# A change to a kernel

A Trainium2 kernel in raw Bass. Each change is traced through the code before it is run; then its result is given, and at the end why.

## The inputs

From the reference program:

~~~python
kernel_name = 'mk_decoder_postln_d1_seqx_r4_4f60dd'
~~~

The reference program's inputs, by name, type and shape:

~~~text
x: float32 [4, 512, 256]
ctx_1024: float32 [4, 512, 256]
L0_attn_q_w: float32 [256, 256]
L0_attn_k_w: float32 [256, 256]
L0_attn_v_w: float32 [256, 256]
L0_attn_b_w: float32 [4, 256]
L0_attn_convq_w: float32 [256, 4]
L0_attn_convk_w: float32 [256, 4]
L0_attn_convv_w: float32 [256, 4]
L0_attn_fir_s: float32 [4, 64, 3]
L0_attn_fir_l: float32 [4, 64, 31]
L0_attn_fir_wd: float32 [4, 64, 64]
L0_attn_g1_w: float32 [512, 316]
L0_attn_g1_b: float32 [512]
L0_attn_g2_w: float32 [20, 512]
L0_attn_g2_b: float32 [20]
L0_attn_value_bias: float32 [4]
L0_attn_log_temp: float32 [4]
L0_attn_floor_logit: float32 [4]
L0_attn_onorm_w: float32 [64]
L0_attn_o_w: float32 [256, 256]
L0_xattn_Wq: float32 [256, 256]
L0_xattn_bq: float32 [256]
L0_xattn_Wk: float32 [256, 256]
L0_xattn_bk: float32 [256]
L0_xattn_Wv: float32 [256, 256]
L0_xattn_bv: float32 [256]
L0_xattn_Wo: float32 [256, 256]
L0_xattn_bo: float32 [256]
L0_ffn_w_gate: int32 [768, 256]
L0_ffn_w_up: int32 [768, 256]
L0_ffn_w_down: int32 [256, 768]
~~~

## The kernel

This version passes the check below. Parts that the changes do not touch are left out, as marked.

~~~python
from contextlib import ExitStack
import numpy as np
import concourse.bass as bass
from concourse import mybir
F32 = mybir.dt.float32
I32 = mybir.dt.int32
BF16 = mybir.dt.bfloat16
ALU = mybir.AluOpType
ACT = mybir.ActivationFunctionType
AX = mybir.AxisListType
P = 128
B, L, D = 4, 512, 256
H, DK = 4, 64
KT = D // P
TT = L // P
# ... lines 16 to 19 left out
GH = 2 * D
NG = 5
HID = 768
MF = HID // P
XH, XD = 16, 16
TOPK = 6
PIECE = 8
NPIECE = D // PIECE
# ... lines 28 to 33 stand in the diff
    c["ident"] = np.eye(P)
    row, col = i[:, None] % DK, i[None, :] % DK
# ... lines 36 to 40 left out
    lev = np.zeros((P, LEVELS - 1, DK // 2))
    for k in range(1, LEVELS):
# ... lines 43 to 49 stand in the diff
    c["select"] = sel
    t = np.arange(HALF)
    f = np.arange(P)
    dft, inv = np.zeros((HALF, 4, P)), np.zeros((P, 4, HALF))
# ... lines 54 to 59 left out
    c["dft"] = dft.reshape(2, P, 4 * P).transpose(1, 0, 2).reshape(P, -1)
    c["idft"] = inv.reshape(P, -1)
    z = np.ones((P, 2, XH)); z[0, 0] = 0.0
    c["not_dc"] = z.reshape(P, -1)
    c["is_dc"] = (1.0 - z).reshape(P, -1)
# ... lines 65 to 71 stand in the diff
    def at(self, rnd, k):
        return rnd * self.n + (self.base + k)
    def two_before(self, rnd):
        return rnd * self.n + (self.base - self.n)
def carve(arena, sizes, at=0):
# ... lines 77 to 110 left out
def layer(nc, dr, out):
    ctx = ExitStack()
    with ctx:
        def sb(name, shape, dt=F32):
            return ctx.enter_context(nc.sbuf_tensor(name, shape, dt))
        def signals(stage, names, free, pair=False):
            return {n: Signal(nc.alloc_semaphore(name=f"{n}_{stage}"), k, (k * pair + 1) if n in free else 0)
# ... lines 118 to 120 left out
        banks = ctx.enter_context(nc.psum_tensor("bank", [P, 8, 512], F32))
        bank = [banks[:, i, :] for i in range(8)]
# ... lines 123 to 125 left out
        arena = sb("arena", [P, 30624])
        v_tiles = v_win[:, :, :].rearrange("p (t two) c -> p t two c", two=2)
        const_shapes = {n: a.shape[1] for n, a in shape_constants().items() if n not in LATE_CONST}
        const = {n: sb("c_" + n, [P, w]) for n, w in const_shapes.items()}
# ... lines 130 to 140 stand in the diff
        wg = as_bf16(late["wg"])
        wd = ffn[0].bitcast(BF16)[:, 0:MF * D].rearrange("p (k n) -> p k n", k=MF)
        stats = sb("stats", [P, BT, NG, 3, H])
        unused = sb("unused", [P, 2, DK])
        def stat_of(b, n, s):
# ... lines 146 to 159 stand in the diff
        xkv_b = sb("xkv_b", [1, 2 * D])
        xo_b = sb("xo_b", [P, D])
        g2_bias = sb("g2_bias", [P, NG * H])
        gate_par = sb("gate_par", [P, 3, H])
# ... lines 164 to 169 left out
        late_loaded = Signal(ctx.enter_context(nc.semaphore("late_loaded")), 0)
# ... lines 171 to 177 left out
        s1 = signals(1, {
# ... lines 179 to 184 left out
        with nc.Block() as block:
            @block.sync
            def _(sp):
                for n in free_1:
                    sp.sem_inc(s1[n].sem, s1[n].base)
                def load_xT(u, b):
                    sp.dma_start(A1[u]["xT"], dr["xT"][b].rearrange("(k p) t -> p k t", p=P))\
                        .then_inc(s1[f"xT_in{u}"].sem, 16)
                def load(dst, src):
                    sp.dma_start(dst, src).then_inc(loaded.sem, 16)
                    n_loads[0] += 1
                load_xT(0, 0)
                sp.dma_start(qkv_w[:], dr["qkv_wT"].rearrange("(k p) n -> p k n", p=P)).then_inc(first_loaded.sem, 16)
                sp.dma_start(conv_w[:], dr["conv_w"].rearrange("(m p) j -> p m j", p=P)).then_inc(first_loaded.sem, 16)
# ... lines 199 to 212 stand in the diff
                load(xq_b[:], dr["xq_b"].rearrange("(a n) -> a n", a=1))
                load(xkv_b[:], dr["xkv_b"].rearrange("(a n) -> a n", a=1))
                load(xo_b[:], dr["xo_b"].partition_broadcast(P))
                load(g2_bias[:], dr["g2_b"].partition_broadcast(P))
                load(gate_par[:, :, :].rearrange("p a h -> p (a h)"), dr["gate_par"].partition_broadcast(P))
                with sp.Fori(1, B // 2) as pair:
                    for u in range(2):
                        sp.wait_ge(s1["proj"].sem, s1["proj"].two_before(pair * 2 + u))
                        load_xT(u, pair * 2 + u)
            @block.tensor
            def _(pe):
                pair_bank = lambda u, m: bank[2 * u + m]
                def project(u, b):
                    pe.wait_ge(s1[f"xT_in{u}"].sem, s1[f"xT_in{u}"].at(pair, 16))
                    pe.wait_ge(s1["sh_out"].sem, s1["sh_out"].two_before(b))
                    for m in range(KT):
                        for k in range(KT):
                            i = nc.tensor.matmul(pair_bank(u, m)[:], qkv_w[:, k, (m + 4) * P:(m + 5) * P], A1[u]["xT"][:, k, :],
                                                 start=(k == 0), stop=(k == KT - 1))
                        i.then_inc(s1["proj"].sem, 1)
                def turn_v(u, b):
                    pe.wait_ge(s1["silu"].sem, s1["silu"].at(b, 2))
                    for w in range(4):
                        pe.wait_ge(s1["v_out"].sem, s1["v_out"].at(b - 1, w + 1))
# ... lines 237 to 241 left out
                        i.then_inc(s1["v_turned"].sem, 1)
                def turn_short(u, b):
                    pe.wait_ge(s1["sh_conv"].sem, s1["sh_conv"].at(b, 6))
                    for i2 in range(2):
                        for t in range(2):
                            for k in range(KT):
                                i = nc.tensor.transpose(pair_bank(u, i2)[:, t * D + k * P:t * D + (k + 1) * P],
# ... lines 249 to 255 stand in the diff
                    project(1, b1)
# ... lines 257 to 261 left out
            def _(act):
                a = nc.scalar.activation
                act.wait_ge(first_loaded.sem, 16 * 4)
                def taps_last(u, b):
                    for m in range(KT):
                        act.wait_ge(s1["proj"].sem, s1["proj"].at(b, m + 1))
                        a(A1[u]["acc"][:, m, :], bank[2 * u + m][:], ACT.Copy, scale=conv_w[:, m + 4, CONV_K - 1:CONV_K])\
                            .then_inc(s1["tap_last"].sem, 1)
                def silus(u, b):
                    for m in range(KT):
                        act.wait_ge(s1["conv"].sem, s1["conv"].at(b, 3 * m + 3))
# ... lines 273 to 278 left out
                def short_out(u, b):
                    for i2 in range(2):
                        act.wait_ge(s1["sh_turned"].sem, s1["sh_turned"].at(b, i2 + 1))
                        nc.scalar.copy(short[:, bass.ds(b * TT + 2 * i2, 2), :],
                                       bank[2 * u + i2][:].rearrange("p (t c) -> p t c", t=2)).then_inc(s1["sh_out"].sem, 1)
# ... lines 284 to 294 left out
                a(inv_temp[:], gate_par[:, 1, :], ACT.Exp, scale=-1.0).then_inc(ready.sem, 1)
                a(floor[:], gate_par[:, 2, :], ACT.Tanh, scale=0.5).then_inc(ready.sem, 1)
# ... lines 297 to 305 stand in the diff
                            if j == 1:
                                dve.wait_ge(s1["tap_last"].sem, s1["tap_last"].at(b, m + 1))
                            else:
                                dve.wait_ge(s1["conv"].sem, s1["conv"].at(b, 3 * m + j - 1))
                            tap_one(nc, A1[u]["acc"][:, m, :], bank[2 * u + m], m + 4, j).then_inc(s1["conv"].sem, 1)
                def short_conv(u, b):
                    dve.wait_ge(s1["silu"].sem, s1["silu"].at(b, 2))
                    for k in range(KT):
                        for j in range(FIR_S):
                            src = A1[u]["vT"][:, k, DK - j:DK - j + L]
                            w = short_w[:, k, FIR_S - 1 - j:FIR_S - j]
                            if j == 0:
                                dve.wait_ge(s1["sh_out"].sem, s1["sh_out"].two_before(b))
                                v.tensor_scalar(A1[u]["sh"][:, k, :], src, w, None, ALU.mult).then_inc(s1["sh_conv"].sem, 1)
                                continue
                            dve.wait_ge(s1["sh_conv"].sem, s1["sh_conv"].at(b, FIR_S * k + j))
# ... lines 322 to 331 left out
                v.tensor_copy(inv_temp5[:], over_last(inv_temp[:], NG)).then_inc(ready.sem, 1)
                v.tensor_scalar(floor[:], floor[:], 0.5, 0.5, ALU.mult, ALU.add).then_inc(ready.sem, 1)
                dve.wait_ge(ready.sem, 4)
                v.tensor_scalar(keep[:], floor[:], -4.0, 1.0, ALU.mult, ALU.add).then_inc(ready.sem, 1)
                g2b = g2_bias[:].rearrange("p (h g) -> p h g", g=NG)
                v.tensor_tensor(g2b[:, :, NG - 1], g2b[:, :, NG - 1], gate_par[:, 0, :], ALU.add).then_inc(ready.sem, 1)
            @block.gpsimd
            def _(pool):
                g = nc.gpsimd
# ... lines 341 to 346 stand in the diff
        filtered = arena[:, 0:WL].rearrange("p (f t c) -> p f t c", f=2, c=D)
        SHORT, DELTA, PLAIN, WIDE, LONG = range(NG)
        TOEP = 2 * DK * PIECE
        toep = [arena[:, WL + i * TOEP:WL + (i + 1) * TOEP].rearrange("p (f c) -> p f c", c=PIECE) for i in range(TOEP_BUFS)]
        A2 = carve(arena, {
            "xT": (KT, L), "kq": (2, 4, L), "k_tok": (2, TT, D), "v_sc": (TT, D),
            "above": (TT, 2, KT, DK), "cross": (TT, 2, KT, DK), "atT": (TT, 2, KT, P), "X": (TT, 2, KT, DK),
            "XT": (TT, 2, P), "Z": (2, 2, 4, DK // 2), "full": (TT, 2, KT, P),
            "S": (2, KT, P), "ss": (32,), "ks": (16,), "C": (16,), "root": (TT, H), "rn": (2, 2 * TT, H), "th": (16,),
            "v_piece": (2, PIECE, B * NJ), "fir_s": (4, DK)},
# ... lines 357 to 359 left out
        A2["sq"] = A2["XT"].rearrange("p t e c -> p (t e c)").rearrange("p (k c) -> p k c", k=KT)
        k_sq = A2["above"].rearrange("p t e k c -> p (t e k c)")
        kq_of = lambda b: A2["kq"][:, b % 2, :, :]
        kT_of, qT_of = (lambda b: kq_of(b)[:, 0:KT, :]), (lambda b: kq_of(b)[:, KT:2 * KT, :])
# ... lines 364 to 370 stand in the diff
            "x_turned": 10, "xt_out": 12, "end_mm": 6, "full_out": 6, "ks_mm": 3, "r_out": 3,
            "u_mm": 4, "u_out": 4, "s_mm": 3, "s_out": 3, "o_mm": 4, "o_out": 4, "early_sq": 32, "corner": 0,
            "v_copied": 1, "fir_mm": 1, "windows_out": 1, "turn_mm": 1, "fir_out": 1}, ())
        toep_in = [ctx.enter_context(nc.semaphore(f"toep_in{i}")) for i in range(TOEP_BUFS)]
# ... lines 375 to 380 stand in the diff
        zw_pair = lambda th: banks[:, zw_first[th]:zw_first[th] + 2, 0:P]
        turn_bank = lambda th: bank[6 + th]
# ... lines 383 to 395 left out
        with nc.Block() as block:
# ... lines 397 to 399 left out
                    sp.dma_start(A2["xT"], dr["xT"][b].rearrange("(k p) t -> p k t", p=P)).then_inc(s2["xT_in"].sem, 16)
# ... lines 401 to 413 left out
                sp.wait_ge(s2["beta_mm"].sem, 1)
# ... lines 415 to 419 left out
                        sp.wait_ge(s2["beta_mm"].sem, s2["beta_mm"].at(b + 1, 1))
# ... lines 421 to 424 left out
            def _(pe):
                mm = nc.tensor.matmul
                def narrow(dst, stationary, moving):
                    for c in (0, DK):
                        i = mm(dst[c:c + DK, :], stationary[:, c:c + DK], moving, start=True, stop=True)
                    return i
                def project(b, m):
                    if m == 0:
                        pe.wait_ge(s2["xT_in"].sem, s2["xT_in"].at(b, 16))
                    if m >= 2:
                        pe.wait_ge(s2["conv"].sem, s2["conv"].at(b, 3 * (m - 1)))
                    elif b:
                        pe.wait_ge(s2["attn_out"].sem, s2["attn_out"].at(b - 1, 4))
                    for k in range(KT):
                        i = mm(proj_bank(m)[:], qkv_w[:, k, m * P:(m + 1) * P], A2["xT"][:, k, :],
                               start=(k == 0), stop=(k == KT - 1))
# ... lines 441 to 451 stand in the diff
                    if n:
                        pe.wait_ge(s2["windows_out"].sem, n)
                    behind = n if first else n - 1
                    if behind > 0:
                        pe.wait_ge(s2["fir_out"].sem, behind)
                    for c in range(PIECE):
                        i = mm(bank[FIR_BANK][32 * (c % 4):32 * (c % 4) + 32, (c // 4) * P:(c // 4 + 1) * P],
                               A2["v_piece"][:, n % 2, c, :], toep[n % TOEP_BUFS][:, :, c], start=True, stop=True)
                    i.then_inc(s2["fir_mm"].sem, 1)
                    if not first:
                        to_tokens(n - 1)
# ... lines 463 to 471 left out
                def turn_k(b):
                    pe.wait_ge(s2["silu"].sem, s2["silu"].at(b, 2))
                    if b:
                        pe.wait_ge(s2["xt_out"].sem, s2["xt_out"].at(b - 1, 12))
                    for i2 in range(2):
                        for t in range(2):
                            for k in range(KT):
                                i = nc.tensor.transpose(turn_bank(i2)[:, t * D + k * P:t * D + (k + 1) * P],
                                                        kT_of(b)[:, k, (2 * i2 + t) * P:(2 * i2 + t + 1) * P], ident[:])
                        i.then_inc(s2["k_turned"].sem, 1)
                def q_norms(b):
                    pe.wait_ge(s2["squares"].sem, s2["squares"].at(b, 2))
# ... lines 484 to 492 stand in the diff
                        pe.wait_ge(s2["full_out"].sem, s2["full_out"].at(b - 1, 6))
# ... lines 494 to 498 left out
                def gram(b, th):
                    pe.wait_ge(s2["kT_out"].sem, s2["kT_out"].at(b, th + 1))
                    if th == 0:
                        pe.wait_ge(s2["ss_eps"].sem, s2["ss_eps"].at(b, 1))
# ... lines 503 to 521 left out
                        pe.wait_ge(s2["silu"].sem, s2["silu"].at(b, 4))
# ... lines 523 to 526 left out
                            pe.wait_ge(s2["beta_th"].sem, s2["beta_th"].at(b, 1))
# ... lines 528 to 602 left out
                def inverse(b, more):
# ... lines 604 to 616 left out
                    blocks_back(b, 1)
                    if more:
# ... lines 619 to 624 stand in the diff
                        i = mm(bank[KS_BANK][:, p * P:(p + 1) * P], kT_of(b)[:, p, t * P:(t + 1) * P], A2["S"][:, t % 2, p, :],
                               start=True, stop=True)
                    i.then_inc(s2["ks_mm"].sem, 1)
                def updates(b, t, more):
# ... lines 629 to 631 left out
                    else:
                        pe.wait_ge(s2["v_scaled"].sem, s2["v_scaled"].at(b, 1))
                        pe.wait_ge(s2["full_out"].sem, s2["full_out"].at(b, 6))
                        if more:
                            pe.wait_ge(s2["beta_th"].sem, s2["beta_th"].at(b + 1, 1))
# ... lines 637 to 665 left out
                def recurrence(b, more):
# ... lines 667 to 672 left out
                    if more:
                        pe.wait_ge(s2["conv"].sem, s2["conv"].at(b + 1, 12))
                    filter_piece(piece[0], first=True)
# ... lines 676 to 681 stand in the diff
                    filter_piece(piece[3])
# ... lines 683 to 700 left out
                    outputs(b, 3)
# ... lines 702 to 712 stand in the diff
                to_tokens(OPENING - 1)
# ... lines 714 to 720 left out
            def _(act):
# ... lines 722 to 729 left out
                def tap_last(b, m):
                    act.wait_ge(s2["proj"].sem, s2["proj"].at(b, m + 1))
                    a(kq_of(b)[:, m, :], proj_bank(m)[:], ACT.Copy, scale=conv_w[:, m, CONV_K - 1:CONV_K])\
                        .then_inc(s2["tap_last"].sem, 1)
                def silu(b, m):
                    act.wait_ge(s2["conv"].sem, s2["conv"].at(b, 3 * m + 3))
                    a(kq_of(b)[:, m, :], kq_of(b)[:, m, :], ACT.Silu).then_inc(s2["silu"].sem, 1)
                def filter_out(n, first=False):
# ... lines 738 to 740 left out
                    nc.scalar.copy(A2["fir_s"], bank[FIR_BANK][:, 0:D].rearrange("p (g t) -> p g t", g=4)[:, :, ::-1])\
                        .then_inc(s2["windows_out"].sem, 1)
                def tokens_out(n):
                    act.wait_ge(s2["turn_mm"].sem, n + 1)
# ... lines 745 to 753 stand in the diff
                        nc.scalar.copy(tok_of(b)[:, 2 * i2:2 * i2 + 2, :],
                                       turn_bank(i2)[:].rearrange("p (t c) -> p t c", t=2)).then_inc(s2["k_out"].sem, 1)
                def q_squares(b):
                    for m in range(KT):
                        act.wait_ge(s2["silu"].sem, s2["silu"].at(b, m + 3))
                        a(A2["sq"][:, m, :], qT_of(b)[:, m, :], ACT.Square).then_inc(s2["squares"].sem, 1)
# ... lines 760 to 769 left out
                def xt_out(b, k, th):
                    n = 2 * (k - 1) + th
                    act.wait_ge(s2["x_turned"].sem, s2["x_turned"].at(b, n + 1))
                    nc.scalar.copy(A2["XT"][:, 2 * th:2 * th + 2, :, :],
                                   turn_bank(th)[:].rearrange("p (t e c) -> p t e c", t=2, e=2)).then_inc(s2["xt_out"].sem, 1)
                def inverse(b, more):
                    for k in range(1, LEVELS):
# ... lines 777 to 780 left out
                        if more and k >= 3:
                            silu(b + 1, k - 3)
                        head_squares(b, 3 * (k - 1), 3)
                    for th in range(2):
                        act.wait_ge(s2["end_mm"].sem, s2["end_mm"].at(b, 2 * th + 2))
# ... lines 786 to 791 stand in the diff
                    nc.scalar.copy(A2["U"], bank[KS_BANK][:, D:2 * D]).then_inc(s2["u_out"].sem, 1)
# ... lines 793 to 821 left out
                for m in range(4):
# ... lines 823 to 828 stand in the diff
                q_squares(0)
                filter_out(0, first=True)
                for n in range(1, OPENING):
# ... lines 832 to 840 left out
            def _(dve):
                v = nc.vector
                def conv(b, m):
                    for j in range(1, CONV_K):
                        if j == 1:
                            dve.wait_ge(s2["tap_last"].sem, s2["tap_last"].at(b, m + 1))
                        else:
                            dve.wait_ge(s2["conv"].sem, s2["conv"].at(b, 3 * m + j - 1))
                        tap_one(nc, kq_of(b)[:, m, :], proj_bank(m), m, j).then_inc(s2["conv"].sem, 1)
                def k_squares(b):
                    dve.wait_ge(s2["k_out"].sem, s2["k_out"].at(b, 2))
                    flat = tok_of(b).rearrange("p t c -> p (t c)")
                    v.tensor_tensor(k_sq, flat, flat, ALU.mult).then_inc(s2["c_steps"].sem, 1)
# ... lines 854 to 857 left out
                def k_factors(b):
                    if b:
                        dve.wait_ge(s2["norms"].sem, s2["norms"].at(b - 1, 2))
                    dve.wait_ge(s2["beta_th"].sem, s2["beta_th"].at(b, 1))
                    v.tensor_scalar(A2["ss"][:, 16:32], A2["th"], 0.5, 0.5, ALU.mult, ALU.add).then_inc(s2["beta_out"].sem, 1)
                    dve.wait_ge(s2["c_steps"].sem, s2["c_steps"].at(b, 2))
                    v.tensor_scalar(A2["ks"], A2["ks"], 1e-6, None, ALU.add).then_inc(s2["c_steps"].sem, 1)
                    dve.wait_ge(s2["c_steps"].sem, s2["c_steps"].at(b, 3))
                    v.reciprocal(A2["ks"], A2["ks"]).then_inc(s2["c_steps"].sem, 1)
# ... lines 867 to 875 stand in the diff
                    v.tensor_tensor(kk, kk, over_last(A2["root"][:, 2 * i2:2 * i2 + 2, :].rearrange("p t h -> p (t h)"), DK),
                                    ALU.mult).then_inc(s2["k_scaled"].sem, 1)
                def gram_masks(b, th):
# ... lines 879 to 885 left out
                    v.tensor_tensor(x, diagonal, wide(const["level0"][:]), ALU.mult).then_inc(s2["x_out"].sem, 1)
                    dve.wait_ge(s2["x_out"].sem, s2["x_out"].at(b, 2 * th + 1))
                    x = x.rearrange("p t e c -> p (t e) c")
                    v.tensor_tensor(x, x, over_tiles(const["ident2"][:], 4), ALU.add).then_inc(s2["x_out"].sem, 1)
# ... lines 890 to 936 left out
                    v.tensor_tensor(A2["R"], A2["v_sc"][:, t, :], bank[KS_BANK][:, 0:D], ALU.subtract).then_inc(s2["r_out"].sem, 1)
                def state_out(b, t):
                    dve.wait_ge(s2["s_mm"].sem, s2["s_mm"].at(b, t + 1))
                    v.tensor_tensor(A2["S"][:, (t + 1) % 2, :, :], bank[S_BANK][:, 0:D].rearrange("p (k c) -> p k c", k=KT),
                                    over_tiles(const["blocks"][:], KT), ALU.mult).then_inc(s2["s_out"].sem, 1)
# ... lines 942 to 949 left out
                def recurrence(b, more):
# ... lines 951 to 955 left out
                    output_out(b, 0)
# ... lines 957 to 965 stand in the diff
                    rest(b, 2)
# ... lines 967 to 978 left out
                for m in range(4):
                    conv(0, m)
# ... lines 981 to 986 stand in the diff
                gram_masks(0, 0)
# ... lines 988 to 1005 left out
                    pool.wait_ge(s2["ss_eps"].sem, s2["ss_eps"].at(b, 1))
# ... lines 1007 to 1041 left out
                        copy_piece(piece[-1] + 2)
        A3 = []
# ... lines 1044 to 1050 stand in the diff
            a3["onT"] = a3["hdnT"][:, 0:KT, :]
            a3["pd"] = a3["sq_a"][:, 0:TT * D].rearrange("p (t c) -> p t c", t=TT)
            a3["on"], a3["xr"] = a3["pv"], a3["ps"]
            A3.append(a3)
        SEEN = (DELTA, WIDE, LONG)
# ... lines 1056 to 1062 stand in the diff
        def of_batch(b):
            return stats[:, b * TT:(b + 1) * TT, :, :, :]
        def squares_of(u, i):
            x = (A3[u]["sq_b"], A3[u]["sq_a"][:, 0:TT * D], A3[u]["sq_a"][:, TT * D:])[i]
# ... lines 1067 to 1069 left out
        with nc.Block() as block:
            @block.sync
            def _(sp):
                for n in free_3:
                    sp.sem_inc(s3[n].sem, s3[n].base)
                sp.dma_start(g1x_w, dr["g1x_wT"].rearrange("(k p) n -> p k n", p=P)).then_inc(g1x_in.sem, 16)
# ... lines 1076 to 1078 left out
                        sp.wait_ge(s3["hdn_mm"].sem, s3["hdn_mm"].two_before(b))
# ... lines 1080 to 1093 left out
            def _(pe):
# ... lines 1095 to 1100 left out
                        pe.wait_ge(s3["st_out"].sem, s3["st_out"].at(b, 0))
# ... lines 1102 to 1104 left out
                    i.then_inc(s3["st_turned"].sem, 1)
                def hidden(u, b, m):
# ... lines 1107 to 1109 left out
                    if m >= 2:
                        pe.wait_ge(s3["gelu"].sem, s3["gelu"].at(b, m - 1))
                    elif u:
                        pe.wait_ge(s3["gelu"].sem, s3["gelu"].at(b - 1, m + 3))
# ... lines 1114 to 1116 left out
                    if m == 0:
                        pe.wait_ge(s3["st_out"].sem, s3["st_out"].at(b, 1))
                    mm(bank[2 + m % 2][:], g1s_w[0:60, m * P:(m + 1) * P], A3[u]["statT"][0:60, :],
                       start=False, stop=True).then_inc(s3["hdn_mm"].sem, 1)
                def logits(u, b):
                    pe.wait_ge(s3["gelu"].sem, s3["gelu"].at(b, GH // P))
                    if u == 0:
# ... lines 1124 to 1134 stand in the diff
                    pe.wait_ge(s3["p_sd"].sem, s3["p_sd"].at(b, 2))
                    if u:
                        pe.wait_ge(s3["st_out"].sem, s3["st_out"].at(b, 1))
# ... lines 1138 to 1152 left out
                            i = nc.tensor.transpose(bank[2 + k][:, t * P:(t + 1) * P], A3[u]["on"][:, t, k * P:(k + 1) * P],
                                                    ident[:])
# ... lines 1155 to 1164 left out
                for pair in range(B // 2):
                    b0, b1 = pair * 2, pair * 2 + 1
                    statistics(0, b0)
                    for m in range(GH // P):
# ... lines 1169 to 1180 stand in the diff
                    turn_o(1, b1)
                    project(1, b1)
            @block.scalar
            def _(act):
# ... lines 1185 to 1192 left out
                def statistics_out(u, b):
                    act.wait_ge(s3["st_turned"].sem, s3["st_turned"].at(b, 1))
                    nc.scalar.copy(A3[u]["statT"][0:60, :], bank[0][0:60, :]).then_inc(s3["st_out"].sem, 1)
                def gelu(u, b, m):
# ... lines 1197 to 1202 stand in the diff
                def mix_squares(u, b):
                    for i2 in range(2):
                        act.wait_ge(s3["mix_mm"].sem, s3["mix_mm"].at(b, i2 + 1))
                        a(A3[u]["sq_b"][:, i2 * 2 * D:(i2 + 1) * 2 * D], mix_bank(u, i2)[:], ACT.Square)\
                            .then_inc(s3["mix_sq"].sem, 1)
                def turned_out(u, b):
                    for k in range(KT):
                        act.wait_ge(s3["o_turned"].sem, s3["o_turned"].at(b, k + 1))
                        a(A3[u]["onT"][:, k, :], bank[2 + k][:], ACT.Copy, scale=onorm[:, 0:1]).then_inc(s3["oT_out"].sem, 1)
                def round_(pair, first, more):
                    b0, b1 = pair * 2, pair * 2 + 1
                    statistics_out(0, b0)
                    for m in range(GH // P):
# ... lines 1216 to 1221 stand in the diff
                    exp(0, b0)
                    for m in range(GH // P):
# ... lines 1224 to 1229 stand in the diff
                    turned_out(0, b0)
                    turned_out(1, b1)
# ... lines 1232 to 1244 left out
            def _(dve):
                v = nc.vector
                def reduce_branch(u, b, i):
                    n = SEEN[i]
                    v.tensor_reduce(stat_of(b, n, 0), branch(n, b), AX.X, ALU.add).then_inc(s3["red"].sem, 1)
# ... lines 1250 to 1252 left out
                    v.tensor_reduce(stat_of(b, n, 1), squares_of(u, i), AX.X, ALU.add).then_inc(s3["sq_used"].sem, 1)
# ... lines 1254 to 1259 left out
                flat = lambda x: x.rearrange("p t h g -> p t (h g)")
                groups = lambda x: x.rearrange("p t h g -> p (t h) g")
# ... lines 1262 to 1268 stand in the diff
                                    ALU.mult).then_inc(s3["lg_pre"].sem, 1)
                    dve.wait_ge(s3["lg_pre"].sem, s3["lg_pre"].at(b, 2))
                    v.tensor_reduce(mx, groups(lg), AX.X, ALU.max).then_inc(s3["lg_pre"].sem, 1)
                    dve.wait_ge(s3["lg_pre"].sem, s3["lg_pre"].at(b, 3))
                    v.tensor_tensor(groups(lg), groups(lg), over_last(mx, NG), ALU.subtract).then_inc(s3["lg_pre"].sem, 1)
                def softmax_after(u, b):
                    lg, w, mx = A3[u]["lg"], A3[u]["w"], A3[u]["mx"].rearrange("p t h -> p (t h)")
                    dve.wait_ge(s3["lg_exp"].sem, s3["lg_exp"].at(b, 1))
                    v.tensor_reduce(mx, groups(lg), AX.X, ALU.add).then_inc(s3["lg_post"].sem, 1)
                    dve.wait_ge(s3["lg_post"].sem, s3["lg_post"].at(b, 1))
                    v.reciprocal(mx, mx).then_inc(s3["lg_post"].sem, 1)
                    dve.wait_ge(s3["lg_post"].sem, s3["lg_post"].at(b, 2))
                    v.tensor_tensor(A3[u]["mx"], A3[u]["mx"], over_tiles(keep[:], TT), ALU.mult).then_inc(s3["lg_post"].sem, 1)
                    dve.wait_ge(s3["lg_post"].sem, s3["lg_post"].at(b, 3))
                    v.tensor_tensor(groups(w), groups(lg), over_last(mx, NG), ALU.mult).then_inc(s3["lg_post"].sem, 1)
                    dve.wait_ge(s3["lg_post"].sem, s3["lg_post"].at(b, 4))
                    w4 = w[:, :, :, 0:NG - 1]
                    v.tensor_tensor(w4, w4, over_tiles(over_last(floor[:], NG - 1), TT), ALU.add)\
                        .then_inc(s3["lg_post"].sem, 1)
                def weigh(u, b):
                    dve.wait_ge(s3["lg_post"].sem, s3["lg_post"].at(b, 5))
# ... lines 1290 to 1305 left out
                        v.tensor_tensor(A3[u]["on"][:, 2 * i2:2 * i2 + 2, :].rearrange("p t (h c) -> p (t h) c", h=H),
                                        mix_bank(u, i2)[:].rearrange("p (g c) -> p g c", c=DK),
                                        over_last(A3[u]["rh"][:, i2 * 8:i2 * 8 + 8], DK), ALU.mult).then_inc(s3["o_norm"].sem, 1)
# ... lines 1309 to 1317 left out
                        dve.wait_ge(s3["st_turned"].sem, s3["st_turned"].at(b - 2, 1))
# ... lines 1319 to 1342 left out
            def _(pool):
                g = nc.gpsimd
                give_back(s2.values())
                heads = lambda x: x.rearrange("p t (h c) -> p t h c", h=H)
# ... lines 1347 to 1349 left out
                        pool.wait_ge(s3["lg_post"].sem, s3["lg_post"].at(b, 5))
# ... lines 1351 to 1387 left out
        with nc.Block() as block:
# ... lines 1389 to 1399 left out
            def _(pe):
# ... lines 1401 to 1422 left out
                def project_q(u, b):
# ... lines 1424 to 1428 left out
                    for f in range(4):
                        o = qf_bank(u, f // 2)[:, (f % 2) * D:(f % 2 + 1) * D]
                        for k in range(KT):
# ... lines 1432 to 1438 stand in the diff
                    pe.wait_ge(s4["cf_out"].sem, s4["cf_out"].at(b, 2))
# ... lines 1440 to 1443 left out
                    for f in range(4):
                        o = kvf_bank(u, f)[:]
                        for k in range(KT):
# ... lines 1447 to 1453 stand in the diff
                    if u == 0:
# ... lines 1455 to 1485 left out
                def project_o(u, b):
# ... lines 1487 to 1489 left out
                    for t in range(TT):
                        for k in range(KT):
                            i = mm(y4_bank(u, t // 2)[:, (t % 2) * D:(t % 2 + 1) * D], A4[u]["oT"][:, k, t * P:(t + 1) * P],
                                   xo_w[:, k, :], start=(k == 0), stop=(k == KT - 1))
# ... lines 1494 to 1500 stand in the diff
                    project_q(0, b0)
# ... lines 1502 to 1899 left out
def kernel(**inputs):
# ... lines 1901 to 1933 left out
    dr = {n: nc.dram_tensor("in_" + n, v.shape, mybir.dt.from_np(v.dtype), kind="ExternalInput").ap()
# ... lines 1935 to 1939 left out
~~~

## The check

Each version is built for the chip and then run in the instruction-level simulator with its race detector on. The run must end, and the outputs must be finite and agree with the reference within bounds. A version can fail by a data race, a semaphore race, a deadlock, NaN or inf, wrong values, a read of memory that it has not written, or a refusal by the build. The simulator fills memory that was never written with NaN and refuses most reads of bytes that still belong to an earlier tile.

## Change 1, to the kernel above

~~~diff
--- before.py
+++ after.py
@@ -28,6 +28,8 @@
 TOEP_BUFS = 4
 HALF = L // 2
 BIG = 3.0e38
+COLS = 32
+PADS = 8
 def shape_constants():
     i = np.arange(P)
     c = {}
@@ -43,7 +45,10 @@
         even = i[:DK][(i[:DK] >> k) % 2 == 0]
         lev[:, k - 1, :] = ((row >> k) % 2 == 1) & ((row >> (k + 1)) == (even[None, :] >> (k + 1)))
     c["levels"] = lev.reshape(P, -1)
-    c["heads"] = (i[:, None] // DK == np.arange(2)[None, :])
+    heads = np.zeros((P, KT, COLS))
+    for m in range(KT):
+        heads[i, m, 2 * m + i // DK] = 1.0
+    c["heads"] = heads
     sel = np.zeros((4, B, NJ, 2, 4, B, NJ // 2))
     for par in range(2):
         sel[:, :, par::2, par] = np.eye(4 * B * (NJ // 2)).reshape(4, B, NJ // 2, 4, B, NJ // 2)
@@ -65,7 +70,7 @@
     row = np.zeros((P, P)); row[0, 0] = L
     c["dc_row"] = row
     return {n: np.ascontiguousarray(a.astype(np.float32).reshape(P, -1)) for n, a in c.items()}
-LATE_CONST = ("dft", "idft")
+LATE_CONST = ("dft", "idft", "not_dc", "is_dc", "dc_row")
 class Signal:
     def __init__(self, sem, per_round, base=0):
         self.sem, self.n, self.base = sem, per_round, base
@@ -130,11 +135,10 @@
         ident = const["ident"]
         levels = const["levels"][:, :].rearrange("p (k c) -> p k c", k=LEVELS - 1)
         late = carve(v_win[:, :, :].rearrange("p t c -> p (t c)"), {
-            "dft": (2, 4 * P), "idft": (4, HALF), "xq_w": (KT, D), "xkv_w": (KT, 2 * D), "xo_w": (KT, D),
+            "dft": (2, 4 * P), "idft": (4, HALF), "not_dc": (2, XH), "is_dc": (2, XH), "dc_row": (1, P), "xq_w": (KT, D), "xkv_w": (KT, 2 * D), "xo_w": (KT, D),
             "ffn_int": (2, KT * HID), "wg": (KT * HID // 2,)})
         dft, idft, xq_w, xkv_w, xo_w = (late[n] for n in ("dft", "idft", "xq_w", "xkv_w", "xo_w"))
-        not_dc = const["not_dc"][:, :].rearrange("p (a h) -> p a h", a=2)
-        is_dc = const["is_dc"][:, :].rearrange("p (a h) -> p a h", a=2)
+        not_dc, is_dc, dc_row = (late[n] for n in ("not_dc", "is_dc", "dc_row"))
         qkv_w = sb("qkv_w", [P, KT, 3 * D])
         ffn = [late["ffn_int"][:, 0, :], late["ffn_int"][:, 1, :], qkv_w[:, :, :].rearrange("p k n -> p (k n)")]
         as_bf16 = lambda w: w.bitcast(BF16)[:, 0:KT * HID].rearrange("p (k n) -> p k n", k=KT)
@@ -146,14 +150,14 @@
             return stats[:, bass.ds(b * TT, TT), n, s, :]
         ffn_in = Signal(ctx.enter_context(nc.semaphore("ffn_in")), 0)
         ffn_ready = Signal(ctx.enter_context(nc.semaphore("ffn_ready")), 0)
-        beta_w = sb("beta_w", [P, KT, H])
+        beta_w = sb("beta_w", [P, KT, COLS])
         conv_w = sb("conv_w", [P, 6, CONV_K])
         short_w = sb("short_w", [P, KT, FIR_S])
         g1x_w = carve(arena, {"g1x_w": (KT, GH)}, at=29600)["g1x_w"]
         wu = as_bf16(g1x_w.rearrange("p k n -> p (k n)"))
         g1s_w = sb("g1s_w", [P, GH])
         g1_bias = sb("g1_bias", [P, GH // P])
-        g2_w = sb("g2_w", [P, GH // P, NG * H])
+        g2_w = sb("g2_w", [P, GH // P, COLS])
         onorm = sb("onorm", [P, 1])
         ow_w = sb("ow_w", [P, KT, D])
         xq_b = sb("xq_b", [1, D])
@@ -199,14 +203,14 @@
                 sp.dma_start(short_w[:], dr["fir_s"].rearrange("(k p) j -> p k j", p=P)).then_inc(first_loaded.sem, 16)
                 sp.dma_start(ident[:], dr["c_ident"]).then_inc(first_loaded.sem, 16)
                 load_xT(1, 1)
-                load(beta_w[:], dr["b_wT"].rearrange("(k p) n -> p k n", p=P))
                 for n in const:
                     if n != "ident":
                         load(const[n][:], dr["c_" + n])
-                sp.wait_ge(s1["pads"].sem, 7)
+                sp.wait_ge(s1["pads"].sem, PADS)
                 load(g1s_w[0:60, :], dr["g1s_wT"])
                 load(g1_bias[:], dr["g1_b"])
-                load(g2_w[:], dr["g2_wT"].rearrange("(k p) n -> p k n", p=P))
+                load(beta_w[:, :, 0:H], dr["b_wT"].rearrange("(k p) n -> p k n", p=P))
+                load(g2_w[:, :, 0:NG * H], dr["g2_wT"].rearrange("(k p) n -> p k n", p=P))
                 load(onorm[0:DK, :], dr["onorm"].rearrange("(p a) -> p a", a=1))
                 load(onorm[DK:P, :], dr["onorm"].rearrange("(p a) -> p a", a=1))
                 load(ow_w[:], dr["o_wT"].rearrange("(k p) n -> p k n", p=P))
@@ -249,7 +253,7 @@
                                                         A1[u]["sh"][:, k, (2 * i2 + t) * P:(2 * i2 + t + 1) * P], ident[:])
                         i.then_inc(s1["sh_turned"].sem, 1)
                 pe.wait_ge(first_loaded.sem, 16 * 4)
-                pe.wait_ge(s1["pads"].sem, 7)
+                pe.wait_ge(s1["pads"].sem, PADS)
                 with pe.Fori(0, B // 2) as pair:
                     b0, b1 = pair * 2, pair * 2 + 1
                     project(0, b0)
@@ -297,9 +301,8 @@
             @block.vector
             def _(dve):
                 v = nc.vector
-                v.memset(g1s_w[32:64, :], 0.0).then_inc(s1["pads"].sem, 1)
                 dve.wait_ge(first_loaded.sem, 16 * 4)
-                dve.wait_ge(s1["pads"].sem, 7)
+                dve.wait_ge(s1["pads"].sem, PADS)
                 def conv(u, b):
                     for m in range(KT):
                         for j in range(1, CONV_K):
@@ -341,6 +344,8 @@
                 for u in range(2):
                     g.memset(A1[u]["vT"][:, 0, 0:DK], 0.0).then_inc(s1["pads"].sem, 1)
                     g.memset(A1[u]["vT"][:, 1, 0:DK], 0.0).then_inc(s1["pads"].sem, 1)
+                g.memset(beta_w[:], 0.0).then_inc(s1["pads"].sem, 1)
+                g.memset(g2_w[:], 0.0).then_inc(s1["pads"].sem, 1)
                 g.memset(half_exp[:, 0, :], -0.5).then_inc(s1["pads"].sem, 1)
                 g.memset(half_exp[:, 1, :], 0.5).then_inc(s1["pads"].sem, 1)
         WL = B * NJ * D
@@ -364,7 +369,7 @@
         tok_of = lambda b: A2["k_tok"][:, b % 2, :, :]
         norms_of = lambda b, a: A2["rn"][:, b % 2, a * TT:(a + 1) * TT, :]
         s2 = signals(2, {
-            "xT_in": 16, "proj": 4, "tap_last": 4, "conv": 12, "silu": 4, "squares": 2, "beta_mm": 1, "ssq_mm": 1,
+            "xT_in": 16, "proj": 4, "tap_last": 4, "conv": 12, "silu": 4, "squares": 2, "beta_mm": 1, "beta_rows": 1, "beta_rows_out": 1, "ssq_mm": 1, "q_rows": 1, "q_rows_out": 1,
             "k_turned": 2, "k_out": 2, "beta_th": 1, "beta_out": 1, "ss_eps": 1, "norms": 2, "c_steps": 5,
             "k_scaled": 2, "k_back": 2, "kT_out": 2, "gram": 2, "cross_out": 2,
             "attn_mm": 2, "attn_out": 4, "v_scaled": 1, "z_mm": 10, "z_out": 10, "w_mm": 10, "x_out": 24,
@@ -375,6 +380,8 @@
         OPENING = 4
         PER_ROUND = (NPIECE - OPENING) // B
         pieces_of = lambda b: range(OPENING + b * PER_ROUND, OPENING + (b + 1) * PER_ROUND)
+        heads = const["heads"][:, :].rearrange("p (m c) -> p m c", m=KT)
+        by_token = lambda x: x.rearrange("p (t c) -> p t c", t=TT)
         KS_BANK, FIR_BANK, S_BANK, O_BANK = 2, 3, 4, 5
         zw_first = (4, 0)
         zw_bank = lambda th, i: bank[zw_first[th] + i]
@@ -441,11 +448,14 @@
                     i.then_inc(s2["proj"].sem, 1)
                 def beta(b):
                     pe.wait_ge(s2["conv"].sem, s2["conv"].at(b, 9))
-                    for t in range(TT):
-                        for k in range(KT):
-                            i = mm(bank[KS_BANK][:, t * H:(t + 1) * H], A2["xT"][:, k, t * P:(t + 1) * P], beta_w[:, k, :],
+                    for k in range(KT):
+                        for t in range(TT):
+                            i = mm(bank[KS_BANK][COLS * t:COLS * (t + 1), 0:P], beta_w[:, k, :], A2["xT"][:, k, t * P:(t + 1) * P],
                                    start=(k == 0), stop=(k == KT - 1))
-                    i.then_inc(s2["beta_mm"].sem, 1)
+                    i.then_inc(s2["beta_rows"].sem, 1)
+                def turn_beta(b):
+                    pe.wait_ge(s2["beta_rows_out"].sem, s2["beta_rows_out"].at(b, 1))
+                    nc.tensor.transpose(bank[KS_BANK][:, P:2 * P], A2["R"][:, 0:P], ident[:]).then_inc(s2["beta_mm"].sem, 1)
                 def filter_piece(n, first=False):
                     pe.wait_ge(toep_in[n % TOEP_BUFS], 32 * (n // TOEP_BUFS + 1))
                     pe.wait_ge(s2["v_copied"].sem, n + 1)
@@ -484,9 +494,12 @@
                     pe.wait_ge(s2["k_out"].sem, s2["k_out"].at(b, 1))
                     for m in range(KT):
                         for t in range(TT):
-                            c = t * H + 2 * m
-                            i = narrow(turn_bank(0)[:, c:c + 2], A2["sq"][:, m, t * P:(t + 1) * P], const["heads"][:])
-                    i.then_inc(s2["ssq_mm"].sem, 1)
+                            i = mm(turn_bank(0)[COLS * t:COLS * (t + 1), 0:P], heads[:, m, :], A2["sq"][:, m, t * P:(t + 1) * P],
+                                   start=(m == 0), stop=(m == KT - 1))
+                    i.then_inc(s2["q_rows"].sem, 1)
+                def turn_norms(b):
+                    pe.wait_ge(s2["q_rows_out"].sem, s2["q_rows_out"].at(b, 1))
+                    nc.tensor.transpose(turn_bank(0)[:, P:2 * P], A2["R"][:, P:2 * P], ident[:]).then_inc(s2["ssq_mm"].sem, 1)
                 def turn_back(b, i2):
                     pe.wait_ge(s2["k_scaled"].sem, s2["k_scaled"].at(b, i2 + 1))
                     if b:
@@ -619,6 +632,8 @@
                         beta(b + 1)
                     corner(b, 0)
                     corner(b, 1)
+                    if more:
+                        turn_beta(b + 1)
                 def state_part(b, t):
                     pe.wait_ge(s2["s_out"].sem, s2["s_out"].at(b, t))
                     for p in range(KT):
@@ -676,6 +691,8 @@
                     if more:
                         q_norms(b + 1)
                     filter_piece(piece[1])
+                    if more:
+                        turn_norms(b + 1)
                     state_part(b, 1)
                     filter_piece(piece[2])
                     updates(b, 1, more)
@@ -702,11 +719,14 @@
                 for m in range(4):
                     project(0, m)
                 beta(0)
+                turn_beta(0)
                 turn_k(0)
                 pe.wait_ge(s2["conv"].sem, s2["conv"].at(0, 12))
                 filter_piece(0, first=True)
                 q_norms(0)
-                for n in range(1, OPENING):
+                filter_piece(1)
+                turn_norms(0)
+                for n in range(2, OPENING):
                     filter_piece(n)
                 turn_back(0, 0)
                 turn_back(0, 1)
@@ -745,9 +765,12 @@
                     nc.scalar.copy(filtered[:, :, :, n * PIECE:(n + 1) * PIECE].rearrange("p f t c -> p f c t"),
                                    bank[FIR_BANK][:, D:2 * D].rearrange("p (f c t) -> p f c t", f=2, c=PIECE))\
                         .then_inc(s2["fir_out"].sem, 1)
+                def beta_rows_out(b):
+                    act.wait_ge(s2["beta_rows"].sem, s2["beta_rows"].at(b, 1))
+                    nc.scalar.copy(A2["R"][:, 0:P], bank[KS_BANK][:, 0:P]).then_inc(s2["beta_rows_out"].sem, 1)
                 def beta_tanh(b):
                     act.wait_ge(s2["beta_mm"].sem, s2["beta_mm"].at(b, 1))
-                    a(A2["th"], bank[KS_BANK][:, 0:16], ACT.Tanh, scale=0.5).then_inc(s2["beta_th"].sem, 1)
+                    a(A2["th"].rearrange("p (t h) -> p t h", t=TT), by_token(bank[KS_BANK][:, P:2 * P])[:, :, 0:H], ACT.Tanh, scale=0.5).then_inc(s2["beta_th"].sem, 1)
                 def k_tokens(b):
                     for i2 in range(2):
                         act.wait_ge(s2["k_turned"].sem, s2["k_turned"].at(b, i2 + 1))
@@ -786,6 +809,7 @@
                         nc.scalar.copy(A2["cross"][DK:P, 2 * th:2 * th + 2, :, :, :].rearrange("p t e k c -> p (t e k c)"),
                                        turn_bank(th)[DK:P, :]).then_inc(s2["xt_out"].sem, 1)
                     if more:
+                        beta_rows_out(b + 1)
                         beta_tanh(b + 1)
                 def u_out(b, t):
                     act.wait_ge(s2["u_mm"].sem, s2["u_mm"].at(b, t + 1))
@@ -823,6 +847,7 @@
                     tap_last(0, m)
                     if m:
                         silu(0, m - 1)
+                beta_rows_out(0)
                 beta_tanh(0)
                 k_tokens(0)
                 silu(0, 3)
@@ -867,9 +892,13 @@
                     dve.wait_ge(s2["c_steps"].sem, s2["c_steps"].at(b, 4))
                     dve.wait_ge(s2["beta_out"].sem, s2["beta_out"].at(b, 1))
                     v.tensor_tensor(A2["C"], A2["ks"], A2["ss"][:, 16:32], ALU.mult).then_inc(s2["c_steps"].sem, 1)
+                def q_rows_out(b):
+                    dve.wait_ge(s2["q_rows"].sem, s2["q_rows"].at(b, 1))
+                    v.tensor_copy(A2["R"][:, P:2 * P], turn_bank(0)[:, 0:P]).then_inc(s2["q_rows_out"].sem, 1)
                 def q_sums(b):
                     dve.wait_ge(s2["ssq_mm"].sem, s2["ssq_mm"].at(b, 1))
-                    v.tensor_scalar(A2["ss"][:, 0:16], turn_bank(0)[:, 0:16], 1e-6, None, ALU.add).then_inc(s2["ss_eps"].sem, 1)
+                    v.tensor_scalar(A2["ss"][:, 0:16].rearrange("p (t h) -> p t h", t=TT), by_token(turn_bank(0)[:, P:2 * P])[:, :, 0:H], 1e-6, None,
+                                    ALU.add).then_inc(s2["ss_eps"].sem, 1)
                 def k_scale(b, i2):
                     dve.wait_ge(s2["norms"].sem, s2["norms"].at(b, 1))
                     kk = tok_of(b)[:, 2 * i2:2 * i2 + 2, :].rearrange("p t (h c) -> p (t h) c", h=H)
@@ -957,9 +986,9 @@
                     if more:
                         k_sums(b + 1)
                         k_factors(b + 1)
+                        q_rows_out(b + 1)
+                        q_sums(b + 1)
                     rest(b, 1)
-                    if more:
-                        q_sums(b + 1)
                     state_out(b, 1)
                     statistic(b, 2)
                     output_out(b, 1)
@@ -981,6 +1010,7 @@
                 k_squares(0)
                 k_sums(0)
                 k_factors(0)
+                q_rows_out(0)
                 q_sums(0)
                 k_scale(0, 0)
                 k_scale(0, 1)
@@ -1044,7 +1074,7 @@
         for u in range(2):
             a3 = carve(arena, {
                 "xT": (KT, L), "x": (TT, D), "statT": (L,),
-                "hdnT": (GH // P, L), "lg": (TT, H, NG), "mx": (TT, H), "w": (TT, H, NG),
+                "hdnT": (GH // P, L), "lgr": (P,), "lg": (TT, H, NG), "mx": (TT, H), "w": (TT, H, NG),
                 "sq_b": (1024,), "sq_a": (2048,), "pv": (TT, D), "ps": (TT, D), "ssh": (TT * H,),
                 "rh": (TT * H,), "ln": (TT, 6), "mv": (TT, 2), "ve": (TT,), "rs": (TT,)}, at=B * NJ * D + u * 10600)
             a3["pwl"] = a3["hdnT"].rearrange("p k c -> p (k c)").rearrange("p (f t c) -> p f t c", t=TT, f=2)
@@ -1056,7 +1086,7 @@
         free_3 = ("hdn_mm", "oT_out", "o_norm", "sq_used", "res")
         s3 = signals(3, {
             "xT3_in0": 16, "xT3_in1": 16, "x3_in0": 16, "x3_in1": 16, "sq_out": 3, "red": 6, "sq_used": 3, "small": 2, "roots": 1,
-            "st_turned": 1, "st_out": 1, "hdn_mm": 4, "gelu": 4, "lg_mm": 1, "lg_pre": 4, "lg_exp": 1, "lg_post": 5,
+            "st_turned": 1, "st_out": 1, "hdn_mm": 4, "gelu": 4, "lg_mm": 1, "lg_rows": 1, "lg_rows_out": 1, "lg_pre": 4, "lg_exp": 1, "lg_post": 5,
             "p_wl": 2, "p_v": 1, "p_sd": 2, "mix_mm": 2, "mix_sq": 2, "mix_ss": 3,
             "r_head": 1, "o_turned": 2, "o_norm": 2, "oT_out": 2, "y_mm": 2, "res": 2, "ln_st": 9, "ln_rs": 1,
             "x1_out": 4}, free_3, pair=True)
@@ -1124,11 +1154,14 @@
                         pe.wait_ge(s3["res"].sem, s3["res"].at(b, 0))
                     else:
                         pe.wait_ge(s3["lg_pre"].sem, s3["lg_pre"].at(b - 1, 1))
-                    for t in range(TT):
-                        for k in range(GH // P):
-                            i = mm(bank[4][:, t * NG * H:(t + 1) * NG * H], A3[u]["hdnT"][:, k, t * P:(t + 1) * P],
-                                   g2_w[:, k, :], start=(k == 0), stop=(k == GH // P - 1))
-                    i.then_inc(s3["lg_mm"].sem, 1)
+                    for k in range(GH // P):
+                        for t in range(TT):
+                            i = mm(bank[4][COLS * t:COLS * (t + 1), 0:P], g2_w[:, k, :], A3[u]["hdnT"][:, k, t * P:(t + 1) * P],
+                                   start=(k == 0), stop=(k == GH // P - 1))
+                    i.then_inc(s3["lg_rows"].sem, 1)
+                def turn_logits(u, b):
+                    pe.wait_ge(s3["lg_rows_out"].sem, s3["lg_rows_out"].at(b, 1))
+                    nc.tensor.transpose(bank[4][:, P:2 * P], A3[u]["lgr"], ident[:]).then_inc(s3["lg_mm"].sem, 1)
                 def mix(u, b):
                     pe.wait_ge(s3["p_wl"].sem, s3["p_wl"].at(b, 2))
                     pe.wait_ge(s3["p_v"].sem, s3["p_v"].at(b, 1))
@@ -1169,12 +1202,14 @@
                         hidden(0, b0, m)
                     logits(0, b0)
                     statistics(1, b1)
+                    turn_logits(0, b0)
                     hidden(1, b1, 0)
                     hidden(1, b1, 1)
                     hidden(1, b1, 2)
                     hidden(1, b1, 3)
                     logits(1, b1)
                     mix(0, b0)
+                    turn_logits(1, b1)
                     mix(1, b1)
                     turn_o(0, b0)
                     project(0, b0)
@@ -1197,6 +1232,9 @@
                     act.wait_ge(s3["hdn_mm"].sem, s3["hdn_mm"].at(b, m + 1))
                     a(A3[u]["hdnT"][:, m, :], bank[2 + m % 2][:], ACT.Gelu, bias=g1_bias[:, m:m + 1])\
                         .then_inc(s3["gelu"].sem, 1)
+                def logits_out(u, b):
+                    act.wait_ge(s3["lg_rows"].sem, s3["lg_rows"].at(b, 1))
+                    nc.scalar.copy(A3[u]["lgr"], bank[4][:, 0:P]).then_inc(s3["lg_rows_out"].sem, 1)
                 def exp(u, b):
                     act.wait_ge(s3["lg_pre"].sem, s3["lg_pre"].at(b, 4))
                     a(A3[u]["lg"], A3[u]["lg"], ACT.Exp).then_inc(s3["lg_exp"].sem, 1)
@@ -1216,6 +1254,7 @@
                         if more and m < len(SEEN):
                             square(0, b0 + 2, m)
                         gelu(0, b0, m)
+                    logits_out(0, b0)
                     if first:
                         roots(1, b1)
                     statistics_out(1, b1)
@@ -1224,6 +1263,7 @@
                         gelu(1, b1, m)
                         if more and m < len(SEEN):
                             square(1, b1 + 2, m)
+                    logits_out(1, b1)
                     exp(1, b1)
                     mix_squares(0, b0)
                     mix_squares(1, b1)
@@ -1262,7 +1302,7 @@
                 def softmax_before(u, b):
                     lg, mx = A3[u]["lg"], A3[u]["mx"].rearrange("p t h -> p (t h)")
                     dve.wait_ge(s3["lg_mm"].sem, s3["lg_mm"].at(b, 1))
-                    v.tensor_tensor(flat(lg), bank[4][:, 0:80].rearrange("p (t n) -> p t n", t=TT),
+                    v.tensor_tensor(flat(lg), by_token(bank[4][:, P:2 * P])[:, :, 0:NG * H],
                                     over_tiles(g2_bias[:], TT), ALU.add).then_inc(s3["lg_pre"].sem, 1)
                     dve.wait_ge(s3["lg_pre"].sem, s3["lg_pre"].at(b, 1))
                     v.tensor_tensor(flat(lg), flat(lg), over_tiles(inv_temp5[:, :, :].rearrange("p h g -> p (h g)"), TT),
@@ -1432,7 +1472,7 @@
                             i = mm(o, A4[u]["XFT"][:, k, f * P:(f + 1) * P], xq_w[:, k, :], start=(k == 0),
                                    stop=(k == KT - 1 and f > 0))
                         if f == 0:
-                            i = mm(o, const["dc_row"][0:1, :], xq_b[:], start=False, stop=True)
+                            i = mm(o, dc_row[0:1, 0, :], xq_b[:], start=False, stop=True)
                         if f % 2:
                             i.then_inc(s4["qf_mm"].sem, 1)
                 def project_kv(u, b):
@@ -1447,7 +1487,7 @@
                             i = mm(o, A4[u]["CFT"][:, k, f * P:(f + 1) * P], xkv_w[:, k, :], start=(k == 0),
                                    stop=(k == KT - 1 and f > 0))
                         if f == 0:
-                            i = mm(o, const["dc_row"][0:1, :], xkv_b[:], start=False, stop=True)
+                            i = mm(o, dc_row[0:1, 0, :], xkv_b[:], start=False, stop=True)
                         i.then_inc(s4["kvf_mm"].sem, 1)
                 def correlation(u, b):
                     pe.wait_ge(s4["cc"].sem, s4["cc"].at(b, 6))
@@ -1494,7 +1534,7 @@
                         if t % 2:
                             i.then_inc(s4["y4_mm"].sem, 1)
                 pe.wait_ge(s4["sentinels"].sem, 4)
-                pe.wait_ge(late_loaded.sem, 16 * 5)
+                pe.wait_ge(late_loaded.sem, 16 * 8)
                 def round_(pair, more):
                     b0, b1 = pair * 2, pair * 2 + 1
                     forward_x(0, b0)
~~~

### Trace

1. Hunks in order.
- Constants: `COLS = 32`, `PADS = 8`.
- `heads` becomes [128, 2, 32].
- `not_dc`, `is_dc` and `dc_row` move into `late`, over `v_win`.
- `beta_w` and `g2_w` become 32 columns wide, are zeroed by `gpsimd`, and are loaded after `pads`.
- The memset of `g1s_w[32:64]` goes.
- `beta` gives rows in bank 2, goes through `A2["R"][:, 0:P]`, and is transposed to columns 128:256.
- q norms do the same in bank 6 through `R[:, P:2P]`. `q_sums` moves before `rest(b, 1)`.
- Logits do the same in bank 4 through the new `lgr`.
- Semaphores added: `beta_rows`, `beta_rows_out`, `q_rows`, `q_rows_out`, `lg_rows`, `lg_rows_out`. The late wait goes from 16*5 to 16*8.

2. Pads count. Before: one on `vector`, four on `vT`, two on `half_exp`, which is 7. After: four, two for the weights, two for `half_exp`, which is 8. `sync`, PE and DVE all wait for `PADS`. The loads of `beta_w` and `g2_w` stand after `sp.wait_ge(s1["pads"].sem, PADS)`, so each DMA follows its memset. Columns past 4 and past 20 hold zero, so no NaN enters the products.

3. Does the removed memset leave unwritten rows? `load(g1s_w[0:60, :], ...)` writes rows 0 to 59, and the matmul reads `g1s_w[0:60, ...]`. Rows 60 to 63 have no printed reader.

4. Space. Constants: +62 for `heads`, -192 for the moved three. Weights: +56 and +48. The net is -26 words per partition. `late` grows from 1024+1024+512+1024+512+3072+768 = 7936 to 8128 words. The shape of `v_win` is left out, so that total has no printed limit. `A3` sums to 1024+1024+512+2048+128+80+16+80+1024+2048+1024+1024+16+16+24+8+4+4 = 10104, under the stride of 10600.

5. Operand rules for the row products. The stationary is [128, 32], the moving [128, 128], and the output 32 partitions from 0, 32, 64 or 96, the same column tiles that `filter_piece` uses. With `k` outside and `t` inside, four groups are open in one bank. The Trainium skill's page on PSUM says that the first matmul clears bits per bank and 32-partition quadrant, so four groups in four quadrants do not harm each other. The second `k` adds to the right partial sum.

6. Layout after the transpose. Row 32t+c, token n goes to partition n, column 32t+c. `by_token(...)[:, :, 0:H]` picks columns 32t to 32t+3. `heads[i, m, 2*m + i // DK]` gives heads 0, 1 for m = 0 and 2, 3 for m = 1, and accumulation over `m` adds zeros elsewhere. The `lg` view takes 20 of 32 columns, in the order of `g2_w`. All 128 partitions and 128 columns of `R` and `lgr` are written before the transposes. The values agree with the former ones.

7. `R` for beta. ACT writes `R[:, 0:P]` after `beta_rows(b+1)`. The last reader of `R` is PE in the updates of batch b-1, earlier on the PE queue, and PE matmuls complete in program order. The next writer is DVE in `rest(b, 1)`, which follows `ks_mm` from a later PE instruction. Both directions close through PE, if `R` is not aliased; its carving is left out.

8. `R` for q norms, during the recurrence. `q_rows_out(b+1)` writes `R[:, P:2P]`. Could `R` of tile 0 be live there? `"r_out": 3` and the branch on `v_scaled` show that tile 0 uses `v_sc` directly. The next write is `rest(b, 1)` on DVE. Had `q_sums` stayed behind it, that write could have met the transpose's read. Now `q_sums` waits for `ssq_mm`, which `turn_norms` increments, before `rest`. Closed.

9. Does that wait deadlock? PE: `q_norms`, `filter_piece(piece[1])`, `turn_norms`, `state_part(b, 1)`. DVE: `output_out(b, 0)`, `k_sums`, `k_factors`, `q_rows_out`, `q_sums`, `rest(b, 1)`. `output_out(b, 0)` needs `outputs(b, 0)`. The passing DVE already ran it before `rest(b, 1)`, which `updates(b, 1)` needs, and the printed PE stretch from `q_norms` to `updates` has no outputs. So it lies earlier. `k_factors` needs `beta_th(b+1)`, already awaited by PE in tile 0's updates. No cycle shows.

10. Bank 2. Beta rows use columns 0:128, the transposed ones 128:256. `turn_beta` waits for `beta_rows_out`, so ACT is done reading. `updates(b, 0)` waits for `beta_th`, so ACT's second read is over before PE writes the bank. ACT reaches `beta_rows_out` after the corner copies, and PE issues both corners before `turn_beta`; no cycle. `xT` reload on `beta_mm` now comes later than the reads, which is safe.

11. Bank 6. `turn_norms` waits for DVE's copy; `filter_piece` between uses bank 3. In the opening, `filter_piece(1)` needs `windows_out` from `filter_out(0, first=True)`, which ACT issues after `q_squares(0)`. DVE reaches `q_rows_out(0)` after `k_factors(0)`. It advances.

12. Bank 4 in stage 3. `logits(1)` waits for `lg_pre.at(b - 1, 1)`, after DVE has read the transposed logits of u = 0. `turn_logits(0)` waited for the ACT copy. `lgr` is per `u`, and the next pair's ACT write follows `lg_rows` from a later PE instruction.

13. Could the shifted `lg_mm` form a cycle? `turn_logits(0)` comes after `statistics(1)`. ACT puts `logits_out(0)` before `roots(1)` and `statistics_out(1)`, so ACT does not block. `turn_logits(1)` comes after `mix(0)`, which waits for products of b0. ACT's `exp(1)` follows `logits_out(1)` and `exp(0)`, so ACT is safe as well. The DVE order around `softmax_before` is left out. If it stood before the reductions of b1, or `softmax_before(1)` before `weigh(0)`, a hang would follow; no printed line says so.

14. Late constants. Five loads plus three is eight, matching `late_loaded.sem, 16 * 8` if the unseen load loop walks `LATE_CONST`. `dc_row[0:1, 0, :]` is [1, 128], as before. Readers of `not_dc` and `is_dc` are left out; work behind a PE result would inherit the wait.

15. Weighing. The riskiest printed access is the reuse of `R[:, P:2P]` inside the recurrence, closed by `dve.wait_ge(s2["ssq_mm"].sem, ...)` before `rest(b, 1)`. What remains is unseen order in stage 3's DVE and the late load. No printed line yields a fault, so the forecast is that this version passes.

Verdict before the run: it passes the check (chance of passing: 75 in 100).

### Result

The version passed the check. It also gave the right result on a Trainium2 chip.

## Why change 1 passed

A near version failed with a semaphore race:

~~~text
SemaphoreRace: SP (I-70) waits for semaphore $118 pads_1 >= 8, which can be met by Pool (I-530) (incremented it to 1), Pool (I-531) (incremented it to 2), DVE (I-425) (incremented it to 3), Pool (I-532) (incremented it to 4), Pool (I-533) (incremented it to 5), Pool (I-534) (incremented it to 6), Pool (I-535) (incremented it to 7), Pool (I-536) (incremented it to 8) and also by Pool (I-530) (incremented it to 1), Pool (I-531) (incremented it to 2), Pool (I-532) (incremented it to 4), Pool (I-533) (incremented it to 5), Pool (I-534) (incremented it to 6), Pool (I-535) (incremented it to 7), Pool (I-536) (incremented it to 8), Pool (I-537) (incremented it to 9): on hardware the wait may pass a [cut]
~~~

From that version to this one:

~~~diff
--- before.py
+++ after.py
@@ -302,5 +302,4 @@
             def _(dve):
                 v = nc.vector
-                v.memset(g1s_w[32:64, :], 0.0).then_inc(s1["pads"].sem, 1)
                 dve.wait_ge(first_loaded.sem, 16 * 4)
                 dve.wait_ge(s1["pads"].sem, PADS)
~~~

The easiest place to break is the `pads` count. The rule behind the message: an increment that a wait does not count, but that could help to meet it in place of one that it counts, must be ordered after the wait or after the increments that it counts. Here `gpsimd` increments it eight times: four `vT` memsets, `g.memset(beta_w[:], 0.0)`, `g.memset(g2_w[:], 0.0)` and two for `half_exp`. `PADS = 8` needs all of them.

The near version kept `v.memset(g1s_w[32:64, :], 0.0).then_inc(s1["pads"].sem, 1)` on DVE. The message lists I-425 on DVE and I-530 to I-537 on Pool: nine increments against `pads_1 >= 8`. The wait could pass with I-537 missing, or with I-425 missing while all eight Pool increments had come. In the second case `load(g1s_w[0:60, :], dr["g1s_wT"])` could start before the zeros were written, and they could overwrite weights in rows 32 to 59. That damage was not run.

The kernel before this change had the DVE memset too, but with six on `gpsimd` that made seven, and its waits asked for 7. Here the memset is gone, and `g1s_w` needs none: the load fills rows 0 to 59 and the matmul reads `g1s_w[0:60, ...]`.

The row products hold by the PSUM page: bits are cleared per bank and quadrant, and the four open groups use four quadrants.

The trace in hindsight. The forecast was right. Step 2 decided it, counting 4 + 2 + 2 = 8 against `PADS`; step 3 closed the removed memset. One sentence of step 8 is false: with `q_sums` behind `rest(b, 1)`, the write of `R` could still not have met the transpose's read. As step 7 says, `rest(b, 1)` follows `ks_mm`, which `state_part(b, 1)` increments after `turn_norms(b + 1)` on the in-order PE queue. So the early `q_sums` is not what closes that access, as step 15 also claims. What must stand before `rest(b, 1)` is `q_rows_out(b + 1)`, since `turn_norms` waits for it. The sums 7936, 8128, 10104 and the net of -26 words recount correctly. Steps 7, 8, 13 and 14 leaned on left-out lines: the carving of `R`, the bodies of `updates` and `rest`, the DVE order around `softmax_before`, and the late load loop. The pass settles for this program that neither stage 3's order nor the new `q_sums` place hangs, and that `late` fits in `v_win`.

To carry over. When a change adds or removes memsets that feed one counting semaphore, add up the increments on every engine, not only the one edited, and compare the sum with each wait meant to cover them all.
